# A change to a kernel

A Trainium2 kernel in raw Bass. Each change is traced through the code before it is run; then its result is given, and at the end why.

## The inputs

From the reference program:

~~~python
kernel_name = 'mk_conv_attn_hybrid_d2_conv_nchw256_7611d1'
~~~

The reference program's inputs, by name, type and shape:

~~~text
x: float32 [4, 256, 64, 64]
L0_conv_w_off: float32 [18, 256, 3, 3]
L0_conv_b_off: float32 [18]
L0_conv_w_conv: float32 [256, 256, 3, 3]
L0_conv_gamma: float32 [256]
L0_conv_beta: float32 [256]
L1_attn_w_qkv: float32 [768, 256]
L1_attn_b_qkv: float32 [768]
L1_attn_rel_pos: float32 [8, 127]
L1_attn_w_out: float32 [256, 256]
L1_attn_b_out: float32 [256]
L1_ffn_router_w: float32 [8, 256]
L1_ffn_w1: float32 [8, 256, 256]
L1_ffn_b1: float32 [8, 256]
L1_ffn_w2: float32 [8, 256, 256]
L1_ffn_b2: float32 [8, 256]
~~~

## The kernel

This version passes the check below. Parts that the changes do not touch are left out, as marked.

~~~python
from contextlib import ExitStack
import concourse.bass as bass
from concourse import mybir
F32 = mybir.dt.float32
I32 = mybir.dt.int32
ALU = mybir.AluOpType
ACT = mybir.ActivationFunctionType
AX_X = mybir.AxisListType.X
P = 128
B, C, H, W = 4, 256, 64, 64
HALVES = C // P
N = H * W
TAPS = 9
OFFS = 2 * TAPS
OPAD = 32
PADW = W + 2
ENTRIES = PADW * PADW
CORNERS = 4
CHUNK = 512
IMG_CHUNKS = N // CHUNK
TILES = B * IMG_CHUNKS
PXT = CHUNK // P
# ... lines 23 to 27 left out
E = 8
# ... lines 29 to 31 left out
STEP_TILES = -(-(TOP_K * N + E * (P - 1)) // (P * IMG_CHUNKS))
EXPERT_TILES = STEP_TILES * IMG_CHUNKS
def upto(value, top):
    return value if isinstance(value, int) else value.with_bounds(min_val=0, max_val=top)
def at_least(eng, semaphore, value):
    if not isinstance(value, int) or value > 0:
        eng.wait_ge(semaphore, value)
# ... lines 39 to 48 left out
def sample_table_stage(nc, x, w_off, b_off, table, keep, const):
# ... lines 50 to 52 left out
    ROUNDS = 2
    STATS = N // CHUNK
    x_v = x.rearrange("b (h p) y x -> b p h (y x)", p=P)
    table_v = table.rearrange("(b y x) (s c) -> b y x s c", b=B, y=PADW, s=CORNERS)
    with ExitStack() as ctx:
# ... lines 58 to 64 left out
        padded = sb("padded", [P, HALVES, PADW, PADW])
        tok = sb("tok", [P, 2, GROUP_TILES, C])
        zero = sb("zero", [P, CORNERS * C])
        group = sb("group", [P, P])
        base = sb("base", [P, ROUNDS, PXT, 4, OFFS])
# ... lines 70 to 97 left out
        dve_gate, pool_gate, sp_gate = sem("dve_gate"), sem("pool_gate"), sem("sp_gate")
# ... lines 99 to 117 left out
        def images(eng, body):
            with eng.Fori(0, B // 2 - 1) as pair:
                body(pair, 0, 2)
                body(pair, 1, 2)
            body(B // 2 - 1, 0, 1)
            body(B // 2 - 1, 1, 0)
        @block.sync
        def _(sp):
            sp.dma_start(ident[:, :], const["ident_c"]).then_inc(const_in, 16)
            sp.dma_start(group[:, :], const["group_c"]).then_inc(const_in, 16)
            sp.dma_start(base[:, :, :, :, :].rearrange("p a b c d -> p (a b c d)"),
# ... lines 129 to 141 left out
            for y, s0, s1 in rows:
                for b in range(B):
                    sp.dma_start(tv[b, y, :, s0 * C:s1 * C],
                                 zero[0:PADW, 0:(s1 - s0) * C]).then_inc(border_out, 16)
            for dy in range(2):
                y0 = 1 - dy
                for xx, s0, s1 in ((PADW - 1, 2 * dy, 2 * dy + 2), (0, 2 * dy, 2 * dy + 1),
                                   (PADW - 2, 2 * dy + 1, 2 * dy + 2)):
                    for b in range(B):
                        sp.dma_start(tv[b, y0:y0 + H, xx, s0 * C:s1 * C],
                                     zero[0:H, 0:(s1 - s0) * C]).then_inc(border_out, 16)
            def write_image(pair, par, more):
                b = pair * 2 + par
                image = b if isinstance(b, int) else sp.snap(upto(b, B - 1))
                for g in range(GROUPS):
                    sp.wait_ge(tok_ready, b * (GROUPS * 4) + 4 * (g + 1))
                    sp.sem_inc(sp_gate, 1)
# ... lines 159 to 166 left out
                if more == 2:
                    sp.wait_ge(turned, b * 16 + 16)
                    sp.wait_ge(padded_ready, b * HALVES + HALVES)
                    sp.sem_inc(sp_gate, 1)
                    behind = b + 2 if isinstance(b, int) else sp.snap(upto(b + 2, B - 1))
# ... lines 172 to 174 left out
            for i in range(2):
                sp.wait_ge(table_out[i], 16 * 8 * 2 * B)
            sp.wait_ge(border_out, 16 * 9 * B)
            sp.wait_ge(boff_in, 64)
        @block.gpsimd
        def _(pool):
            pool.memset(boff[:, :], 0.0).then_inc(boff_zero, 1)
            pool.memset(power[:, :], -0.5).then_inc(set_up, 1)
            pool.memset(zero[:, :], 0.0).then_inc(set_up, 1)
            pool.memset(woff[:, :, :, OFFS:OPAD], 0.0).then_inc(set_up, 1)
            pool.memset(padded[:, :, :, :], 0.0).then_inc(set_up, 1)
# ... lines 186 to 189 left out
            def pad_image(pair, par, more):
                b = pair * 2 + par
                at_least(pool, off_ready, b * 2)
                for h in range(HALVES):
                    pool.wait_ge(normed, b * 2 + h + 1)
                    pool.sem_inc(pool_gate, 1)
                    pool.tensor_copy(padded[:, h, 1:H + 1, 1:W + 1],
# ... lines 197 to 202 left out
        def _(dve):
# ... lines 204 to 207 left out
            def normalize(pair, par):
# ... lines 209 to 216 left out
                dve.sem_inc(dve_gate, 1)
# ... lines 218 to 236 left out
            def place_samples(pair, par, more):
# ... lines 238 to 241 left out
                image = upto(b, B - 1)
# ... lines 243 to 246 left out
                for r in range(ROUNDS):
                    here = ps_pos[:, r, :].rearrange("p (q j o) -> p q j o", q=PXT, j=4)[:, :, :, 0:OFFS]
                    dve.wait_ge(off_turned, b * 2 + r + 1)
                    dve.tensor_tensor(pos[:, :, :, :], here, base[:, r, :, :, :], ALU.add).then_inc(pos_taken, 1)
# ... lines 251 to 281 left out
        def _(act):
            act.wait_ge(boff_in, 64)
            def copy_image(pair, par, more):
                b = pair * 2 + par
                for g in range(GROUPS):
                    at_least(act, table_out[g % 2], (b * 2 + g // 2) * 128)
# ... lines 288 to 298 left out
        def _(pe):
# ... lines 300 to 305 left out
            def image(pair, par, more):
# ... lines 307 to 322 left out
                for r in range(ROUNDS):
                    pe.wait_ge(off_kept, b * 2)
                    pe.wait_ge(padded_ready, b * 2 + 2)
                    for h in range(HALVES):
                        for t in range(TAPS):
                            ky, kx = t // 3, t % 3
                            for j in range(4):
                                y = 8 * (4 * r + j) + ky
                                last = pe.matmul(ps_off[OPAD * j:OPAD * (j + 1), r, :], woff[:, h, t, :],
                                                 padded[:, h, y:y + 8, kx:kx + W],
# ... lines 333 to 344 left out
def conv_stage(nc, w_conv, gamma, beta, table, conv, keep):
# ... lines 346 to 356 left out
    with ExitStack() as ctx:
# ... lines 358 to 378 left out
        sp_gate = sem("conv_sp_gate")
# ... lines 380 to 404 left out
        def _(sp):
# ... lines 406 to 412 left out
            with sp.Fori(0, TILES // 2) as k:
                for par in range(2):
                    at = sp.snap(k * (2 * CHUNK) + par * CHUNK)
                    sp.wait_ge(conv_kept, k * 2 + par + 1)
                    sp.sem_inc(sp_gate, 1)
                    sp.dma_start(conv_v[:, :, bass.ds(at, CHUNK)], conv_sb[:, par, :, :])\
# ... lines 419 to 422 left out
        def _(pool):
            pool.memset(power[:, :], -0.5).then_inc(bn_step, 1)
            def step(s, par, k):
                pool.wait_ge(idx_ready, s + 1)
                for g in range(GATHERS):
                    if not isinstance(s, int) or s * GATHERS + g >= RING:
                        pool.wait_ge(mixed, s * GATHERS + g - RING + 1)
                        pool.sem_inc(pool_gate, 1)
                    q, t = slot_of(g)
                    pool.indirect_dma_start(rows[:, g % RING, :], None, table,
                                            bass.IndirectOffsetOnAxis(idx[:, par, q * TAPS + t:q * TAPS + t + 1], 0))\
# ... lines 434 to 438 left out
        def _(act):
            def conv_copy(par, n):
                act.wait_ge(conv_ready, n + 1)
                if not isinstance(n, int) or n >= 2:
                    act.wait_ge(conv_out[par], (n // 2) * 16 if isinstance(n, int) else upto(n >> 1, TILES) * 16)
                act.activation(conv_sb[:, par, :, :].rearrange("p m n -> p (m n)"),
                               ps_conv[:, par, :, :].rearrange("p m n -> p (m n)"), ACT.Copy).then_inc(conv_kept, 1)
            def step(s, par, k):
                act.wait_ge(idx_ready, s + 1)
                def file(n):
                    act.wait_ge(turned, s * NPAIR + n + 1)
                    half, t = n // TAPS, n % TAPS
                    if n == 0 and (not isinstance(s, int) or s >= 2):
# ... lines 452 to 455 left out
                for n in range(NPAIR):
                    for g in (2 * n, 2 * n + 1):
                        q, t = slot_of(g)
                        act.wait_ge(rows_in[g % RING], (s * (GATHERS // RING) + g // RING + 1) * 16)
                        if not isinstance(s, int) or s * NPAIR + n >= MIX:
# ... lines 461 to 466 left out
                    if n == 4 and (not isinstance(s, int) or s >= 2):
# ... lines 468 to 474 left out
        def _(dve):
# ... lines 476 to 484 left out
            def step(s, par, k):
                for n in range(NPAIR):
# ... lines 487 to 504 left out
                    if n == 2:
                        load_indices(upto((s + 1) & (TILES - 1), TILES - 1) if not isinstance(s, int) else s + 1,
                                     1 - par)
                    if n == 6 and (not isinstance(s, int) or s >= 2):
                        count(s - 2, par, s - 2 if isinstance(s, int) else upto(s - 2, TILES - 1))
# ... lines 510 to 526 left out
        def _(pe):
            pe.wait_ge(weights_in, 16 * (TAPS + 2))
            def product(s, par, kc):
                t, h = kc // HALVES, kc % HALVES
                pe.wait_ge(filed, s * NPAIR + TAPS + t + 1)
                if kc == 0 and (not isinstance(s, int) or s >= 2):
# ... lines 533 to 538 left out
            def step(s, par, k):
                for n in range(NPAIR):
                    pe.wait_ge(mixed, s * GATHERS + 2 * n + 2)
                    if not isinstance(s, int) or s * NPAIR + n >= MIX:
# ... lines 543 to 551 left out
                    if not isinstance(s, int) or s >= 1:
# ... lines 553 to 556 left out
def token_stage(nc, x, conv, d, out, keep):
    ident, bn_scale, bn_shift = keep["ident"], keep["bn_scale"], keep["bn_shift"]
    SUBS = CHUNK // P
    STEPS = TILES
    T_STEP, T_IMG = STEP_TILES, EXPERT_TILES
    T_ALL = T_IMG * B
    RING = 3
    assert T_STEP % RING == 0
    HID_LAG, OUT_LAG, STORE_LAG = 1, 2, 4
    SCATTER = 16 * TOP_K * SUBS
    REGION = N + P
    BUFFER = E * REGION
    x_v = x.rearrange("b (h p) y x -> b p h (y x)", p=P)
    conv_v = conv.rearrange("(h p) (b n) -> b p h n", p=P, b=B)
# ... lines 571 to 573 left out
    slots = nc.dram_tensor("slots", (2 * BUFFER, C), F32, kind="Internal").ap()
    results = [nc.dram_tensor(f"results{i}", (T_IMG * P, C), F32, kind="Internal").ap() for i in range(2)]
    base = nc.dram_tensor("firsts", (STEPS, P, SUBS * C), F32, kind="Internal").ap()
    with ExitStack() as ctx:
# ... lines 578 to 603 left out
        zero = sb("c_zero", [P, C])
# ... lines 605 to 637 left out
        place = sb("place", [P, SUBS, E])
# ... lines 639 to 643 left out
        row_hist = sb("row_hist", [P, STEPS, TOP_K * SUBS])
        gate_hist = sb("gate_hist", [P, STEPS, TOP_K * SUBS])
        pad_f = sb("pad_f", [P, E])
        pad_idx = sb("pad_idx", [P, E], I32)
# ... lines 648 to 655 left out
        ids = sb("ids", [1, OUT_LAG + T_ALL + T_STEP + E])
        packing = sb("packing", [1, 2, IMG_CHUNKS + 1, E])
        words_f = sb("words_f", [1, 2, IMG_CHUNKS + 1])
        words = sb("words", [1, 2, STEPS + 1], I32)
        row_in = sb("row_in", [1, T_ALL], I32)
        w1_of = sb("w1_of", [1, T_ALL], I32)
# ... lines 662 to 670 left out
        acc = sb("acc", [P, SUBS, C])
# ... lines 672 to 677 left out
        py = ps("py", [P, CHUNK])
# ... lines 679 to 729 left out
        padded = sem("padded")
        pads_out = sem("pads_out")
        table_order = sem("table_order")
        table_ready = sem("table_ready")
# ... lines 734 to 744 left out
        acc_in = sem("acc_in")
        acc_half = sem("acc_half")
        acc_done = sem("acc_done")
        out_turned = sem("out_turned")
        out_kept = sem("out_kept")
        stored = sem("stored")
        sp_gate, dve_gate, pool_gate = sem("c_sp_gate"), sem("c_dve_gate"), sem("c_pool_gate")
        pe_gate, act_gate = sem("c_pe_gate"), sem("c_act_gate")
# ... lines 753 to 755 left out
        def steps(eng, step, flush=None):
            for img in range(B + 2):
                i0 = img * IMG_CHUNKS
                if img == B + 1 and flush is not None:
                    flush()
                step(i0, 0, img)
                with eng.Fori(0, IMG_CHUNKS // 2 - 1) as k:
                    step(k * 2 + (i0 + 1), 1, img)
                    step(k * 2 + (i0 + 2), 0, img)
                step(i0 + IMG_CHUNKS - 1, 1, img)
        def has_front(i):
            return not isinstance(i, int) or i + 1 < STEPS
        def has_input(i):
            return not isinstance(i, int) or i + 2 < STEPS
        def has_routes(i, att):
            return not (isinstance(i, int) and i == 0) if att else isinstance(i, int) and i == STEPS
        def starts_image(i):
            return isinstance(i, int) and i % IMG_CHUNKS == 0
        def expert_of(eng, m):
            at = m if isinstance(m, int) else upto(m, STEPS)
            loaded = {}
            def who(t, lag):
                w, j = divmod(t - lag + OUT_LAG, E)
                if w not in loaded:
                    at_ap = words[0:1, w, at:at + 1] if isinstance(at, int) else words[0:1, w, bass.ds(at, 1)]
                    loaded[w] = eng.value_load(at_ap, min_val=0, max_val=8 ** E - 1)
                return upto((loaded[w] >> (3 * j)) & (E - 1), E - 1)
            return who
        def stages(img):
            return img < B, 1 <= img <= B, img >= 2
        def columns(eng, i):
            if isinstance(i, int):
                return i % IMG_CHUNKS * CHUNK + SHIFT, (i + 1) % IMG_CHUNKS * CHUNK
            return (eng.snap(upto((i & (IMG_CHUNKS - 1)) * CHUNK + SHIFT, N - BODY)),
# ... lines 790 to 800 stand in the diff
                body, rest = columns(sp, nxt)
                image = nxt // IMG_CHUNKS if isinstance(nxt, int) else sp.snap(upto(nxt >> 3, B - 1))
                at_least(sp, x_turned, turned)
                sp.sem_inc(sp_gate, 1)
                for src, dst in ((x_v, xl), (conv_v, yl)):
                    sp.dma_start(dst[:, par, :, 0:BODY], src[image, :, :, bass.ds(body, BODY)])\
                      .then_inc(loads_in[par], 16)
                    sp.dma_start(dst[:, par, :, BODY:CHUNK], src[image, :, :, bass.ds(rest, REST)])\
                      .then_inc(loads_in[par], 16)
            load(0, 0, 0)
# ... lines 811 to 818 left out
            sp.dma_start(rel.rearrange("p (h k) -> p h k", k=WIN),
                         bass.AP(d["rel_rev"].tensor, 0, [[1, WIN], [2 * WIN - 1, HEADS], [1, WIN]]))\
# ... lines 821 to 831 left out
            load(1, 1, 0)
            for h in range(HALVES):
                rows = slice(h * P, (h + 1) * P)
                sp.dma_start(w2[:, h, :, :], d["w_2"][:, rows, :].rearrange("e p n -> p e n")).then_inc(experts_in, 16)
            sp.dma_start(b1[:, :, :].rearrange("p e h -> p (e h)"), d["b_1"])\
              .then_inc(experts_in, 16)
# ... lines 838 to 845 stand in the diff
                    e = sp.value_load(w1_of[0:1, entry], min_val=0, max_val=E - 1)
                    at_least(sp, hid_ready, g - RING + 1)
# ... lines 848 to 854 stand in the diff
                    else:
                        image = img - 1
                        row = sp.snap(upto((g - image * T_IMG) * P, (T_IMG - 1) * P))
                    sp.wait_ge(y_kept, g + 1)
                    sp.sem_inc(sp_gate, 1)
                    r = (t - STORE_LAG) % RING
                    sp.dma_start(results[image % 2][bass.ds(row, P), :], ys[:, r, :]).then_inc(ys_out[r], 16)
# ... lines 862 to 883 stand in the diff
                    sp.sem_inc(sp_gate, 1)
                    sp.dma_start(base[which, :, :], first[:, :]).then_inc(first_out, 16)
                if com:
                    body, rest = columns(sp, c)
                    sp.wait_ge(out_kept, (c + 1) * 2)
                    sp.sem_inc(sp_gate, 1)
                    sp.dma_start(out_v[img - 2, :, :, bass.ds(body, BODY)], final[:, :, 0:BODY]).then_inc(stored, 16)
# ... lines 891 to 897 stand in the diff
                sp.wait_ge(loads_in[par], 64 * (STEPS // 2 + 1))
            sp.wait_ge(first_out, 16 * STEPS)
            for r in range(RING):
                sp.wait_ge(ys_out[r], 16 * (T_ALL // RING))
        @block.gpsimd
        def _(pool):
# ... lines 904 to 907 left out
            pool.memset(zero[:, :], 0.0).then_inc(tables, 1)
# ... lines 909 to 917 left out
            def scatter(i, par):
                pool.wait_ge(placed, i + 1)
                pool.sem_inc(pool_gate, 1)
                for u in range(SUBS):
                    for k in range(TOP_K):
                        pool.indirect_dma_start(
                            slots, bass.IndirectOffsetOnAxis(scat_idx[:, par, k, u:u + 1], 0),
                            tok[:, par, u, :], None).then_inc(scattered[par], 16)
# ... lines 926 to 941 left out
            add_x(1, 1)
            add_bo(0, 0)
            inverse_root(0, 1)
# ... lines 945 to 958 stand in the diff
                    add_x(i + 2, par)
                if com:
                    if isinstance(c, int) and c % IMG_CHUNKS == 0:
                        all_results(img - 1)
                    pool.wait_ge(cidx_ready, c + 1)
                    pool.sem_inc(pool_gate, 1)
                    for u in range(SUBS):
                        for k in range(TOP_K):
# ... lines 967 to 972 stand in the diff
                    at_least(pool, first_out, i * 16)
                    pool.tensor_tensor(first[:, :], res[:, par, :, :].rearrange("p u c -> p (u c)"),
                                       tok[:, par, :, :].rearrange("p u c -> p (u c)"), ALU.add)\
# ... lines 976 to 982 stand in the diff
                pool.wait_ge(scattered[par], SCATTER * (STEPS // 2))
            pool.wait_ge(pads_out, 16 * E * B)
        @block.scalar
        def _(act):
# ... lines 987 to 991 left out
            def relu(i, par):
                act.wait_ge(loads_in[par], (half_of(i) + 1) * 64)
                for h in range(HALVES):
# ... lines 995 to 1008 stand in the diff
                    e = who(t, HID_LAG)
                    for f in range(HALVES):
                        last = act.activation(hid_t[:, (par + t + 1) % 2, f, :], ph[:, f * P:(f + 1) * P], ACT.Gelu,
                                              bias=b1[:, e, f:f + 1])
                    last.then_inc(hid_kept, 1)
            def keep_x(j):
                act.wait_ge(x_turned, j + 1)
                at_least(act, bo_added, j)
# ... lines 1017 to 1020 left out
            def keep_q(j):
                act.wait_ge(q_ready, j + 1)
                at_least(act, scored, j * SUBS)
# ... lines 1024 to 1046 left out
            keep_q(0)
            keep_k(0)
            keep_x(1)
            def step(i, par, img):
# ... lines 1051 to 1056 stand in the diff
                    exp_scores(i, 0)
                if has_routes(i, att):
                    exp_logits(i - 1)
                if front:
# ... lines 1061 to 1075 stand in the diff
                if front:
                    keep_k(i + 1)
                slot(1)
                if att:
                    keep_probs(i, 0)
                slot(2)
                if att:
                    keep_probs(i, 1)
                slot(3)
                slot(4)
# ... lines 1086 to 1088 left out
                slot(5)
                slot(6)
                if com:
                    for v in range(2):
                        act.wait_ge(out_turned, c * 2 + v + 1)
                        at_least(act, stored, c * 32)
# ... lines 1095 to 1097 left out
                if att and has_input(i):
                    keep_x(i + 2)
                slot(7)
                if att:
                    act.wait_ge(n2_turned, i + 1)
                    act.activation(tok_t[:, :, :].rearrange("p h n -> p (h n)"), ga_all, ACT.Copy).then_inc(n2_kept, 1)
                slot(8)
# ... lines 1105 to 1111 stand in the diff
            dve.wait_ge(weights_in, 16 * WEIGHTS)
            dve.wait_ge(tables, TABLES)
# ... lines 1114 to 1121 stand in the diff
                    at_least(dve, ys_out[r], (m * (T_STEP // RING) + (t - OUT_LAG) // RING) * 16)
                    dve.tensor_tensor(ys[:, r, :], py[:, 0:C], b2[:, who(t, OUT_LAG), :], ALU.add)\
                       .then_inc(y_kept, 1)
            def places(i, par, img):
                def chained(ins):
                    ins.then_inc(place_order, 1)
                    dve.wait_ge(place_order, porder.next(i))
                def over_u(a):
                    return a.unsqueeze(1).broadcast_to([P, SUBS, E])
                def over_e(a):
                    return a[:, :].unsqueeze(2).broadcast_to([P, SUBS, E])
                porder.begin()
                dve.wait_ge(ranked, i + 1)
                before_ = pf[:, 0:SUBS * E].rearrange("p (u e) -> p u e", e=E)
                chained(dve.tensor_tensor(place[:, :, :], before_, over_u(filled[:, :]), ALU.add))
                dve.tensor_tensor(filled[:, :], filled[:, :], pf[:, 64:64 + E], ALU.add)
                chained(dve.tensor_tensor(place[:, :, :], place[:, :, :], over_u(region[:, img % 2, :]), ALU.add))
                chained(dve.tensor_tensor(place[:, :, :], place[:, :, :], sel[:, :, :], ALU.mult))
                dve.tensor_reduce(high[:, :], place[:, :, :], AX_X, ALU.max)
                chained(dve.tensor_reduce(both[:, :], place[:, :, :], AX_X, ALU.add))
                dve.tensor_tensor(is_high[:, :, :], place[:, :, :], over_e(high), ALU.is_equal)
                chained(dve.tensor_tensor(both[:, :], both[:, :], high[:, :], ALU.subtract))
                chained(dve.tensor_tensor(sel[:, :, :], sel[:, :, :], is_high[:, :, :], ALU.subtract))
                hist = i if isinstance(i, int) else upto(i, STEPS - 1)
                dve.tensor_tensor(weighed[:, :, :], is_high[:, :, :], comb[:, :, :], ALU.mult)
                chained(dve.tensor_tensor(comb[:, :, :], sel[:, :, :], comb[:, :, :], ALU.mult))
                dve.tensor_reduce(gate_hist[:, hist, 0:SUBS], weighed[:, :, :], AX_X, ALU.add)
                dve.tensor_reduce(gate_hist[:, hist, SUBS:2 * SUBS], comb[:, :, :], AX_X, ALU.add)
                at_least(dve, scattered[par], half_of(i) * SCATTER)
                for k, rows in enumerate((high, both)):
                    dve.tensor_copy(row_hist[:, hist, k * SUBS:(k + 1) * SUBS], rows[:, :])
                    last = dve.tensor_scalar(scat_idx[:, par, k, :], rows[:, :], -1.0, None, ALU.add)
                last.then_inc(placed, 1)
                porder.end()
            def tile_table(img):
# ... lines 1157 to 1162 left out
                at_least(dve, pads_out, 16 * E * img)
                dve.tensor_tensor(pad_f[:, :], filled[:, :], row_id[:, :], ALU.add)
                chained(dve.tensor_scalar(gap[:, :], filled[:, :], float(P - 1), None, ALU.add))
                dve.tensor_scalar(pad_idx[:, :], pad_f[:, :], first_row, None, ALU.add).then_inc(padded, 1)
# ... lines 1167 to 1184 left out
                own = ids[:, OUT_LAG + img * T_IMG:OUT_LAG + (img + 1) * T_IMG]
# ... lines 1186 to 1196 left out
                for w in range(2):
                    for j in range(IMG_CHUNKS + 1):
# ... lines 1199 to 1202 left out
                n = img * IMG_CHUNKS
                dve.tensor_copy(words[:, :, n:n + IMG_CHUNKS + 1], words_f[:, :, :]).then_inc(table_ready, 1)
# ... lines 1205 to 1211 left out
            def norm_stats(nth, j, rows, ordered):
# ... lines 1213 to 1215 left out
                dve.sem_inc(dve_gate, 1)
# ... lines 1217 to 1262 left out
            def shift(i, v):
                last_step = isinstance(i, int) and i % IMG_CHUNKS == IMG_CHUNKS - 1
# ... lines 1265 to 1294 left out
            def route(i):
                dve.wait_ge(route_exp, i + 1)
                routed_on(i, dve.tensor_reduce(rsum[:, :], rexp[:, :, :], AX_X, ALU.add))
                routed_on(i, dve.reciprocal(rsum[:, :], rsum[:, :]))
                routed_on(i, dve.tensor_tensor(rprob[:, :, :], rexp[:, :, :], over_e(rsum), ALU.mult))
                mine = rprob[:, :, :].unsqueeze(3).broadcast_to([P, SUBS, E, E])
                other = rprob[:, :, :].unsqueeze(2).broadcast_to([P, SUBS, E, E])
                before_ = lower[:, :].rearrange("p (e f) -> p e f", f=E).unsqueeze(1).broadcast_to([P, SUBS, E, E])
                routed_on(i, dve.tensor_tensor(same[:, :, :, :], other, mine, ALU.is_equal))
                dve.tensor_tensor(more[:, :, :, :], other, mine, ALU.is_gt)
                routed_on(i, dve.tensor_tensor(same[:, :, :, :], same[:, :, :, :], before_, ALU.mult))
                routed_on(i, dve.tensor_tensor(more[:, :, :, :], more[:, :, :, :], same[:, :, :, :], ALU.add))
                routed_on(i, dve.tensor_reduce(rank[:, :, :], more[:, :, :, :], AX_X, ALU.add))
                routed_on(i, dve.tensor_scalar(sel[:, :, :], rank[:, :, :], 1.5, None, ALU.is_lt))
                routed_on(i, dve.tensor_tensor(chosen[:, :, :], sel[:, :, :], rprob[:, :, :], ALU.mult))
                routed_on(i, dve.tensor_reduce(rsum[:, :], chosen[:, :, :], AX_X, ALU.add))
                routed_on(i, dve.tensor_scalar(rsum[:, :], rsum[:, :], 1e-12, None, ALU.max))
                routed_on(i, dve.reciprocal(rsum[:, :], rsum[:, :]))
                dve.tensor_tensor(comb[:, :, :], chosen[:, :, :], over_e(rsum), ALU.mult).then_inc(comb_ready, 1)
                rorder.end()
            def step(i, par, img):
# ... lines 1316 to 1331 stand in the diff
                if com:
                    which = c if isinstance(c, int) else upto(c, STEPS - 1)
                    dve.tensor_copy(cgate[:, par, :], gate_hist[:, which, :])
                    mine = (P, TOP_K * SUBS, E)
                    ins = dve.tensor_tensor(region_of[:, :, :], row_hist[:, which, :].unsqueeze(2).broadcast_to(mine),
# ... lines 1337 to 1340 left out
                                      shrink[:, img % 2, :].unsqueeze(1).broadcast_to(mine), ALU.mult)\
                       .then_inc(cidx_order, 1)
                    dve.wait_ge(cidx_order, 3 * c + 2)
                    dve.tensor_reduce(shift_by[:, :], region_of[:, :, :], AX_X, ALU.add).then_inc(cidx_order, 1)
# ... lines 1345 to 1359 stand in the diff
                if front:
# ... lines 1361 to 1368 stand in the diff
                    dve.wait_ge(acc_in, (c + 1) * 16)
                    for u in range(SUBS):
                        dve.wait_ge(got_in[u], (c + 1) * 32)
                        dve.scalar_tensor_tensor(acc[:, u, :], got[:, 0, u, :], cgate[:, par, u:u + 1], acc[:, u, :],
                                                 ALU.mult, ALU.add).then_inc(acc_half, 1)
                    for u in range(SUBS):
                        dve.wait_ge(acc_half, c * SUBS + u + 1)
                        dve.scalar_tensor_tensor(acc[:, u, :], got[:, 1, u, :], cgate[:, par, SUBS + u:SUBS + u + 1],
                                                 acc[:, u, :], ALU.mult, ALU.add).then_inc(acc_done, 1)
                slot(5)
# ... lines 1379 to 1382 left out
                slot(6)
                if att:
                    at_least(dve, scattered[par], half_of(i) * SCATTER)
                    normalize(1, i, res[:, par, :, :], lambda u: tok[:, par, u, :], n2_ready)
                    border.end()
                slot(7)
                if att and has_input(i):
                    first_stats(i + 2)
                if routes and not new_image:
                    places(i - 1, 1 - par, img)
                slot(8)
                if att and has_input(i):
                    first_norm(i + 2)
# ... lines 1396 to 1402 stand in the diff
            pe.wait_ge(weights_in, 16 * WEIGHTS)
            pe.matmul(ga[:, 0, :], flip, rel, start=True, stop=True).then_inc(bias_turned, 1)
            pe.wait_ge(tables, TABLES)
# ... lines 1406 to 1420 stand in the diff
                    r = (t - HID_LAG) % RING
                    for f in range(HALVES):
                        for h in range(HALVES):
# ... lines 1424 to 1430 stand in the diff
                    e = who(t, OUT_LAG)
                    for f in range(HALVES):
                        last = pe.matmul(py[:, 0:C], hid_t[:, (par + t) % 2, f, :], w2[:, f, e, :],
                                         start=(f == 0), stop=(f == HALVES - 1))
                    last.then_inc(y_ready, 1)
            def turn_x(j, par):
                pe.wait_ge(summed, j + 1)
                at_least(pe, v_kept, j)
# ... lines 1439 to 1486 left out
            def count_before(i):
                pe.wait_ge(comb_ready, i + 1)
                chosen_by = sel[:, :, :].rearrange("p u e -> p (u e)")
                pe.matmul(pf[:, 0:SUBS * E], strict[:, :], chosen_by, start=True, stop=False)
                for u in range(1, SUBS):
                    pe.matmul(pf[:, u * E:SUBS * E], ones[:, :], chosen_by[:, 0:(SUBS - u) * E],
                              start=False, stop=(u == SUBS - 1))
                for u in range(SUBS):
                    last = pe.matmul(pf[:, 64:64 + E], ones[:, :], sel[:, u, :], start=(u == 0), stop=(u == SUBS - 1))
                last.then_inc(ranked, 1)
# ... lines 1497 to 1500 left out
            make_v(0)
            turn_x(1, 1)
            def step(i, par, img):
# ... lines 1504 to 1509 stand in the diff
                    at_least(pe, n2_kept, i)
                    score(i, 0)
                if front:
                    turn_normed(i + 1)
                    make_q(i + 1)
                if att:
# ... lines 1516 to 1532 stand in the diff
                slot(1)
                if att:
                    pe.wait_ge(shifted, 2 * i + 2)
                    turn_probs(i, 0)
                slot(2)
# ... lines 1538 to 1543 stand in the diff
                    pe.wait_ge(p_kept, (i + 1) * SUBS)
                    pe.wait_ge(v_kept, i + 1)
                    for w in range(WINS):
                        for g in range(PAIRS):
# ... lines 1548 to 1554 left out
                slot(5)
# ... lines 1556 to 1563 left out
                slot(6)
                if com:
                    for v in range(2):
                        pe.wait_ge(acc_done, c * SUBS + 2 * v + 2)
                        at_least(pe, out_kept, c * 2 + v)
                        if routes:
                            pe.wait_ge(placed if new_image else route_in, i)
                        for h in range(HALVES):
                            for u in (2 * v, 2 * v + 1):
                                at = h * 256 + (u % 2) * P
                                last = turn(pf[:, at:at + P], acc[:, u, h * P:(h + 1) * P])
                        last.then_inc(out_turned, 1)
                if att and has_input(i):
                    turn_x(i + 2, par)
                slot(7)
                if routes and not new_image:
                    if com:
                        pe.wait_ge(out_kept, (c + 1) * 2)
                    count_before(i - 1)
# ... lines 1583 to 1588 left out
                slot(8)
                if att:
                    pe.wait_ge(n2_kept, i + 1)
                    if com:
                        pe.wait_ge(out_kept, (c + 1) * 2)
                    if routes:
                        pe.wait_ge(placed, i)
                    for u in range(SUBS):
                        for h in range(HALVES):
                            last = pe.matmul(pf[:, 128 + u * E:128 + (u + 1) * E], tok_t[:, h, u * P:(u + 1) * P],
                                             wr[:, h, :], start=(h == 0), stop=(h == HALVES - 1))
                    last.then_inc(routed, 1)
# ... lines 1601 to 1607 stand in the diff
        "ident": ctx.enter_context(nc.sbuf_tensor("ident", [P, P], F32)),
        "bn_scale": ctx.enter_context(nc.sbuf_tensor("bn_scale", [P, HALVES], F32)),
        "bn_shift": ctx.enter_context(nc.sbuf_tensor("bn_shift", [P, HALVES], F32)),
    }
def gather_buffers(nc, ctx):
    return {
        "idx_all": ctx.enter_context(nc.sbuf_tensor("idx_all", [P, B, 2, 4, PXT, TAPS], I32)),
        "wts_all": ctx.enter_context(nc.sbuf_tensor("wts_all", [P, B, 2, 4, PXT, TAPS, CORNERS], F32)),
    }
def constants():
# ... lines 1618 to 1621 left out
    base = np.zeros((P, 2, PXT, 4, TAPS, 2), np.float32)
    base[..., 0] = 2 * (16 * r + 4 * j + q) + p // W + t // 3 - 1
    base[..., 1] = p % W + t % 3 - 1 + 0 * (r + q + j)
# ... lines 1625 to 1632 left out
    return {
# ... lines 1634 to 1641 left out
        "base_c": base.reshape(P, -1),
# ... lines 1643 to 1646 left out
def build(nc, d, out):
    with ExitStack() as ctx:
        table = nc.dram_tensor("table", (B * ENTRIES, CORNERS * C), F32, kind="Internal").ap()
        conv = nc.dram_tensor("conv_raw", (C, B * N), F32, kind="Internal").ap()
# ... lines 1651 to 1684 left out
def kernel(**inputs):
# ... lines 1686 to 1691 left out
    out = nc.dram_tensor("out", (B, C, H, W), F32, kind="ExternalOutput").ap()
# ... lines 1693 to 1695 left out
~~~

## The check

Each version is built for the chip and then run in the instruction-level simulator with its race detector on. The run must end, and the outputs must be finite and agree with the reference within bounds. A version can fail by a data race, a semaphore race, a deadlock, NaN or inf, wrong values, a read of memory that it has not written, or a refusal by the build. The simulator fills memory that was never written with NaN and refuses most reads of bytes that still belong to an earlier tile.

## Change 1, to the kernel above

~~~diff
--- before.py
+++ after.py
@@ -790,11 +790,15 @@
                     eng.snap(upto(((i + 1) & (IMG_CHUNKS - 1)) * CHUNK, N - REST)))
         def half_of(i):
             return i // 2 if isinstance(i, int) else upto(i >> 1, STEPS)
-        def tile(m, t, lag):
+        def tile(m, t, lag, old=False):
             g = m * T_STEP + t - lag
-            if isinstance(m, int) and not 0 <= g < T_ALL:
+            if isinstance(m, int) and (not 0 <= g < T_ALL or m % IMG_CHUNKS == 0 and old != (t < lag)):
                 return None
             return g
+        def due(t, i):
+            if not starts_image(i) or i >= STEPS:
+                return (t,)
+            return {6: (0, 1, 2, 3), 7: (4, 5), 8: (6, 7, 8)}.get(t, ())
         @block.sync
         def _(sp):
             def load(nxt, par, turned):
@@ -838,8 +842,8 @@
             sp.dma_start(b2[:, :, :].rearrange("p e n -> p (e n)"), d["b_2"].partition_broadcast(P))\
               .then_inc(experts_in, 16)
             load(2, 0, 1)
-            def expert_slot(m, t, img):
-                g = tile(m, t, 0)
+            def expert_slot(m, t, img, old=False):
+                g = tile(m, t, 0, old)
                 if g is not None:
                     entry = slice(g, g + 1) if isinstance(g, int) else bass.ds(upto(g, T_ALL - 1), 1)
                     row = sp.value_load(row_in[0:1, entry], min_val=0, max_val=2 * BUFFER - P)
@@ -848,7 +852,7 @@
                     sp.sem_inc(sp_gate, 1)
                     sp.dma_start(xs[:, t % RING, :], slots[bass.ds(row, P), :]).then_inc(xs_in[t % RING], 16)
                     sp.dma_start(w1[:, t % RING, :, :], w1_v[e, :, :, :]).then_inc(xs_in[t % RING], 16)
-                g = tile(m, t, STORE_LAG)
+                g = tile(m, t, STORE_LAG, old)
                 if g is not None:
                     if isinstance(g, int):
                         image, row = g // T_IMG, g % T_IMG * P
@@ -862,22 +866,25 @@
             def step(i, par, img):
                 att, exp, com = stages(img)
                 m, c = i - IMG_CHUNKS, i - 2 * IMG_CHUNKS
+                if exp and starts_image(i):
+                    for t in range(STORE_LAG):
+                        expert_slot(m, t, img, old=True)
+                if att and has_input(i):
+                    load((i + 3) & (STEPS - 1), 1 - par, i + 2)
+                if com:
+                    which = c if isinstance(c, int) else sp.snap(upto(c, STEPS - 1))
+                    at_least(sp, out_turned, c * 2)
+                    sp.sem_inc(sp_gate, 1)
+                    sp.dma_start(acc[:, :, :].rearrange("p u c -> p (u c)"), base[which, :, :]).then_inc(acc_in, 16)
                 if exp and isinstance(m, int) and m % IMG_CHUNKS == 0:
                     sp.wait_ge(table_ready, img)
                     for half in range(2):
                         sp.wait_ge(scattered[half], SCATTER * (IMG_CHUNKS // 2) * img)
                     sp.wait_ge(pads_out, 16 * E * img)
                     sp.sem_inc(sp_gate, 1)
-                if com:
-                    which = c if isinstance(c, int) else sp.snap(upto(c, STEPS - 1))
-                    at_least(sp, out_turned, c * 2)
-                    sp.sem_inc(sp_gate, 1)
-                    sp.dma_start(acc[:, :, :].rearrange("p u c -> p (u c)"), base[which, :, :]).then_inc(acc_in, 16)
                 for t in range(T_STEP):
                     if exp:
                         expert_slot(m, t, img)
-                    if t == 1 and att and has_input(i):
-                        load((i + 3) & (STEPS - 1), 1 - par, i + 2)
                 if att:
                     which = i if isinstance(i, int) else sp.snap(upto(i, STEPS - 1))
                     sp.wait_ge(first_ready, i + 1)
@@ -891,7 +898,7 @@
                     sp.dma_start(out_v[img - 2, :, :, bass.ds(rest, REST)], final[:, :, BODY:CHUNK]).then_inc(stored, 16)
             def flush():
                 for t in range(STORE_LAG):
-                    expert_slot(STEPS, t, B + 1)
+                    expert_slot(STEPS, t, B + 1, old=True)
             steps(sp, step, flush)
             sp.wait_ge(stored, 32 * STEPS)
             for par in range(2):
@@ -945,14 +952,6 @@
             def step(i, par, img):
                 att, exp, com = stages(img)
                 c = i - 2 * IMG_CHUNKS
-                new_image = isinstance(i, int) and i % IMG_CHUNKS == 0
-                if new_image and exp:
-                    scatter(i - 1, 1 - par)
-                if exp and isinstance(i, int) and i % IMG_CHUNKS == 0:
-                    pool.wait_ge(padded, img)
-                    for e in range(E):
-                        pool.indirect_dma_start(slots, bass.IndirectOffsetOnAxis(pad_idx[:, e:e + 1], 0),
-                                                zero[:, :], None).then_inc(pads_out, 16)
                 if att and has_front(i):
                     add_bo(i + 1, 1 - par)
                 if att and has_input(i):
@@ -967,6 +966,13 @@
                             pool.indirect_dma_start(got[:, k, u, :], None, results[img % 2],
                                                     bass.IndirectOffsetOnAxis(cidx[:, par, k * SUBS + u:k * SUBS + u + 1], 0))\
                                 .then_inc(got_in[u], 16)
+                if starts_image(i) and exp:
+                    scatter(i - 1, 1 - par)
+                if exp and isinstance(i, int) and i % IMG_CHUNKS == 0:
+                    pool.wait_ge(padded, img)
+                    for e in range(E):
+                        pool.indirect_dma_start(slots, bass.IndirectOffsetOnAxis(pad_idx[:, e:e + 1], 0),
+                                                zero[:, :], None).then_inc(pads_out, 16)
                 if att:
                     inverse_root(1, i)
                     pool.wait_ge(n2_ready, i + 1)
@@ -976,7 +982,7 @@
                         .then_inc(first_ready, 1)
                     if has_input(i):
                         inverse_root(0, i + 2)
-                    if not new_image:
+                    if not starts_image(i):
                         scatter(i - 1, 1 - par)
             steps(pool, step)
             for par in range(2):
@@ -995,14 +1001,14 @@
                     last = act.activation(yl[:, par, h, :], yl[:, par, h, :], ACT.Relu,
                                           bias=bn_shift[:, h:h + 1], scale=bn_scale[:, h:h + 1])
                 last.then_inc(relued, 1)
-            def expert_slot(m, t, par, who):
-                g = tile(m, t, 0)
+            def expert_slot(m, t, par, who, old=False):
+                g = tile(m, t, 0, old)
                 if g is not None:
                     act.wait_ge(xs_turned, g + 1)
                     at_least(act, hid_ready, g - 1)
                     act.activation(xs_t[:, (par + t) % 2, :, :].rearrange("p h n -> p (h n)"), pt[:, 0:C],
                                    ACT.Copy).then_inc(xs_kept, 1)
-                g = tile(m, t, HID_LAG)
+                g = tile(m, t, HID_LAG, old)
                 if g is not None:
                     act.wait_ge(hid_ready, g + 1)
                     at_least(act, y_ready, g - 1)
@@ -1051,6 +1057,21 @@
                 att, exp, com = stages(img)
                 front = att and has_front(i)
                 m, c = i - IMG_CHUNKS, i - 2 * IMG_CHUNKS
+                who = expert_of(act, m) if exp else None
+                if exp and starts_image(i):
+                    for t in range(OUT_LAG):
+                        expert_slot(m, t, par, who, old=True)
+                    who = None
+                def slot(place):
+                    nonlocal who
+                    if not exp:
+                        return
+                    for t in due(place, i):
+                        if who is None:
+                            act.wait_ge(table_ready, img)
+                            act.sem_inc(act_gate, 1)
+                            who = expert_of(act, m)
+                        expert_slot(m, t, par, who)
                 if front:
                     keep_normed(i + 1)
                 if att:
@@ -1061,15 +1082,6 @@
                     keep_q(i + 1)
                 if att and has_input(i):
                     relu(i + 2, par)
-                who = None
-                if exp:
-                    if isinstance(m, int) and m % IMG_CHUNKS == 0:
-                        act.wait_ge(table_ready, img)
-                        act.sem_inc(act_gate, 1)
-                    who = expert_of(act, m)
-                def slot(t):
-                    if exp:
-                        expert_slot(m, t, par, who)
                 slot(0)
                 if att:
                     exp_scores(i, 1)
@@ -1105,7 +1117,7 @@
             def flush():
                 who = expert_of(act, STEPS)
                 for t in range(OUT_LAG):
-                    expert_slot(STEPS, t, 0, who)
+                    expert_slot(STEPS, t, 0, who, old=True)
             steps(act, step, flush)
         @block.vector
         def _(dve):
@@ -1114,8 +1126,8 @@
             dve.wait_ge(experts_in, 16 * EXPERTS)
             forder, border = Tally(FRONT_K), Tally(BACK_K)
             rorder, porder, torder = Tally(ROUTE_K), Tally(PLACE_K), Tally(TABLE_K)
-            def expert_slot(m, t, par, who):
-                g = tile(m, t, OUT_LAG)
+            def expert_slot(m, t, par, who, old=False):
+                g = tile(m, t, OUT_LAG, old)
                 if g is not None:
                     dve.wait_ge(y_ready, g + 1)
                     r = (t - OUT_LAG) % RING
@@ -1316,16 +1328,27 @@
                 att, exp, com = stages(img)
                 front = att and has_front(i)
                 m, c = i - IMG_CHUNKS, i - 2 * IMG_CHUNKS
+                who = expert_of(dve, m) if exp else None
+                if exp and starts_image(i):
+                    for t in range(OUT_LAG):
+                        expert_slot(m, t, par, who, old=True)
+                    who = None
+                def slot(place):
+                    nonlocal who
+                    if not exp:
+                        return
+                    for t in due(place, i):
+                        if who is None:
+                            dve.wait_ge(table_ready, img)
+                            dve.sem_inc(dve_gate, 1)
+                            who = expert_of(dve, m)
+                        expert_slot(m, t, par, who)
                 if att:
                     border.begin()
                     shift(i, 0)
                 routes, new_image = has_routes(i, att), starts_image(i)
                 if routes:
                     take_logits(i - 1)
-                if routes and new_image:
-                    route(i - 1)
-                    places(i - 1, 1 - par, img - 1)
-                    tile_table(img - 1)
                 if att:
                     divide(i, 0)
                     shift(i, 1)
@@ -1345,15 +1368,6 @@
                     dve.wait_ge(cidx_order, 3 * c + 3)
                     dve.tensor_tensor(cidx[:, par, :], row_hist[:, which, :], shift_by[:, :], ALU.subtract)\
                        .then_inc(cidx_ready, 1)
-                who = None
-                if exp:
-                    if isinstance(m, int) and m % IMG_CHUNKS == 0:
-                        dve.wait_ge(table_ready, img)
-                        dve.sem_inc(dve_gate, 1)
-                    who = expert_of(dve, m)
-                def slot(t):
-                    if exp:
-                        expert_slot(m, t, par, who)
                 slot(0)
                 if att:
                     divide(i, 1)
@@ -1361,8 +1375,11 @@
                     keep_k(i + 1)
                 slot(1)
                 slot(2)
-                if routes and not new_image:
+                if routes:
                     route(i - 1)
+                if routes and new_image:
+                    places(i - 1, 1 - par, img - 1)
+                    tile_table(img - 1)
                 slot(3)
                 slot(4)
                 if com:
@@ -1396,7 +1413,7 @@
             def flush():
                 who = expert_of(dve, STEPS)
                 for t in range(OUT_LAG):
-                    expert_slot(STEPS, t, 0, who)
+                    expert_slot(STEPS, t, 0, who, old=True)
             steps(dve, step, flush)
         @block.tensor
         def _(pe):
@@ -1406,15 +1423,15 @@
             pe.wait_ge(experts_in, 16 * EXPERTS)
             def turn(dst, src):
                 return pe.matmul(dst, src, ident[:, :], is_transpose=True, start=True, stop=True)
-            def expert_slot(m, t, par, who):
-                g = tile(m, t, 0)
+            def expert_slot(m, t, par, who, old=False):
+                g = tile(m, t, 0, old)
                 if g is not None:
                     pe.wait_ge(xs_in[t % RING], (m * (T_STEP // RING) + t // RING + 1) * 32)
                     at_least(pe, xs_kept, g)
                     for h in range(HALVES):
                         last = turn(pt[:, h * P:(h + 1) * P], xs[:, t % RING, h * P:(h + 1) * P])
                     last.then_inc(xs_turned, 1)
-                g = tile(m, t, HID_LAG)
+                g = tile(m, t, HID_LAG, old)
                 if g is not None:
                     pe.wait_ge(xs_kept, g + 1)
                     at_least(pe, hid_kept, g)
@@ -1424,7 +1441,7 @@
                             last = pe.matmul(ph[:, f * P:(f + 1) * P], w1[:, r, h, f * P:(f + 1) * P],
                                              xs_t[:, (par + t + 1) % 2, h, :], start=(h == 0), stop=(h == HALVES - 1))
                     last.then_inc(hid_ready, 1)
-                g = tile(m, t, OUT_LAG)
+                g = tile(m, t, OUT_LAG, old)
                 if g is not None:
                     pe.wait_ge(hid_kept, g + 1)
                     at_least(pe, y_kept, g)
@@ -1504,6 +1521,21 @@
                 att, exp, com = stages(img)
                 front = att and has_front(i)
                 m, c = i - IMG_CHUNKS, i - 2 * IMG_CHUNKS
+                who = expert_of(pe, m) if exp else None
+                if exp and starts_image(i):
+                    for t in range(OUT_LAG):
+                        expert_slot(m, t, par, who, old=True)
+                    who = None
+                def slot(place):
+                    nonlocal who
+                    if not exp:
+                        return
+                    for t in due(place, i):
+                        if who is None:
+                            pe.wait_ge(table_ready, img)
+                            pe.sem_inc(pe_gate, 1)
+                            who = expert_of(pe, m)
+                        expert_slot(m, t, par, who)
                 if att:
                     pe.wait_ge(k_kept_act, i + 1)
                     pe.wait_ge(k_kept_dve, i + 1)
@@ -1516,17 +1548,6 @@
                     pe.wait_ge(shifted, 2 * i + 1)
                     score(i, 1)
                 routes, new_image = has_routes(i, att), starts_image(i)
-                if routes and new_image:
-                    count_before(i - 1)
-                who = None
-                if exp:
-                    if isinstance(m, int) and m % IMG_CHUNKS == 0:
-                        pe.wait_ge(table_ready, img)
-                        pe.sem_inc(pe_gate, 1)
-                    who = expert_of(pe, m)
-                def slot(t):
-                    if exp:
-                        expert_slot(m, t, par, who)
                 slot(0)
                 if front:
                     make_k(i + 1)
@@ -1538,6 +1559,8 @@
                 if att:
                     pe.wait_ge(p_kept, i * SUBS + 2)
                     turn_probs(i, 1)
+                if routes and new_image:
+                    count_before(i - 1)
                 slot(3)
                 slot(4)
                 if att:
@@ -1601,7 +1624,7 @@
             def flush():
                 who = expert_of(pe, STEPS)
                 for t in range(OUT_LAG):
-                    expert_slot(STEPS, t, 0, who)
+                    expert_slot(STEPS, t, 0, who, old=True)
             steps(pe, step, flush)
 def keep_buffers(nc, ctx):
     return {
~~~

### Trace

1. Hunks in order.
- `tile` gains `old`; at int m with m % 8 == 0 it splits t < lag from t >= lag. `due(t, i)` is new and maps slot places to tile numbers.
- SP `expert_slot` takes `old`. SP `step` runs old slots first, then `load` (xl, yl), then the acc load, then the table waits. SP `flush` uses `old=True`.
- Pool: `scatter(i - 1)` and the pad scatters move after the `got` gathers.
- ACT, DVE and PE: `expert_slot` takes `old`; `slot` waits `table_ready` lazily at the first due tile; the flushes use `old=True`.
- DVE: `route`, `places` and `tile_table` at a new image move from before `divide(i, 0)` to after `slot(2)`.
- PE: `count_before(i - 1)` at a new image moves from before `slot(0)` to after `turn_probs(i, 1)`, which follows `slot(2)`.

2. Constants. B = 4, N = 4096, IMG_CHUNKS = 8, TILES = STEPS = 32. With E = 8, and TOP_K = 2 as `mine`/`high`/`both` and the `for k, rows` pair suggest, STEP_TILES = ceil((8192 + 1016) / 1024) = 9, matching the slots 0 to 8. Then T_IMG = 72 and T_ALL = 288. `steps` runs img 0 to 5; the first step of each image has int i = 0, 8, 16, 24, 32, 40.

3. `tile` by hand. `and` binds tighter than `or`, so the split applies only inside the m % 8 == 0 term. At m = 0, old=True, g is negative and None comes back. At m = 8, lag 2, old: t = 0 gives g = 72 + 0 - 2 = 70 and t = 1 gives 71; without old, t = 2 gives 72. At m = 32 the flush takes 286 and 287. Loop steps have m % 8 in 1 to 6, so no non-int case needs the split. Each g is served exactly once and in order.

4. Is `words` read before it is written, or overwritten while read, by the old slots? At m = 8 the old `who` loads words[.., 0, 8], written by `tile_table(0)` through `words[:, :, n:n + IMG_CHUNKS + 1]` (0 to 8). `tile_table(1)` writes 8 to 16 later, at i = 16. PE loads in its old slots before `count_before`, whose `ranked` increment DVE awaits in `places`. ACT loads before `exp_logits`, which `route` depends on through `route_exp`. At m = 0 the lazy `who` never loads. This place is ordered by `dve.wait_ge(ranked, i + 1)` and `dve.wait_ge(route_exp, i + 1)`.

5. i = 8 (img 1, m = 0), tracing table production. `due(0, 8)` to `due(5, 8)` are empty, because `starts_image(8)` holds and 8 < 32. So PE passes slots 0 to 2 with no table wait and runs `count_before(7)`. DVE passes slots 0 to 2, runs `route(7)`, `places(7, 1, 0)` and `tile_table(0)`, so `table_ready` = 1. Slots 6, 7 and 8 then wait for `table_ready` >= 1 and run tiles 0 to 3, 4 to 5, 6 to 8. i = 16 and 24 go the same way with 2 and 3.

6. Could SP or Pool close a cycle at i = 8, 16 or 24? SP first issues the old tiles, the x/conv load and the acc load, then waits `table_ready`, `scattered`, `pads_out`. Pool issues the gathers on `cidx_ready`, which DVE raises before `slot(0)`. It then waits `placed` and `padded`, which DVE raises after `slot(2)` without any tile of the new image. DVE reads `got_in` and `acc_in` after `slot(4)`, and both were issued without the new table. `inverse_root(1, i)` comes on Pool after the pad scatters, while DVE's `normalize(1, ...)` follows `slot(6)`. Its tiles need `pads_out`, which Pool issued earlier. The printed order is consistent; the body of `all_results` is left out.

7. `pf` use by the moved `count_before`: it writes columns 0 to 71. The com transposes over `pf` at `slot(6)` come afterwards, behind `pe.wait_ge(placed if new_image else route_in, i)`, so DVE has finished `places` reading `pf` by then. Before it, `take_logits(i - 1)` reads columns 128 upwards of that tensor; PE's `comb_ready` wait follows DVE's `route`, which comes after `take_logits` in DVE's queue and through the `route_exp` chain. A bank overlap is not exposed here.

8. i = 32, the last step with `exp`. `stages(4)` gives att = `4 < 4` = False, exp = True, com = True; m = 24, c = 16. `has_routes(32, False)` returns `isinstance(i, int) and i == STEPS`, True, and `new_image` is True. So image 3's table must be built in this step: `tile_table(img - 1)` = `tile_table(3)`.
Does `due` hold the tiles back here as at 8, 16 and 24? Its first line is `if not starts_image(i) or i >= STEPS: return (t,)`. 32 >= 32 holds, so `due(0, 32)` = (0,).

9. DVE at i = 32. The old tiles run first and then `who = None`. After `take_logits(31)` and the `cidx` work comes `slot(0)`: t = 0, `who is None`, so `dve.wait_ge(table_ready, img)` asks for 4. That wait precedes `expert_slot`, so it is issued even though `tile(24, 0, OUT_LAG)` returns None.
The visible increment of `table_ready` is the `words` copy in `tile_table`, `.then_inc(table_ready, 1)`. It ran at i = 8, 16, 24, for a value of 3. The fourth is `tile_table(3)`, which stands on the same queue after `slot(2)`. DVE waits for an increment that only its own later instruction makes.

10. Could another increment supply the fourth? SP, ACT, DVE and PE all wait for `table_ready` >= img with one increment per image, and the version before ran `tile_table(img - 1)` immediately ahead of that wait. An extra increment in left-out lines would let those waits pass a table early; none is printed.
PE closes a second, independent cycle: its `slot(0)` at i = 32 also waits `table_ready` >= 4, while `count_before(31)` comes after `slot(2)`. Even if DVE got through, `places` waits `ranked` >= 32, which PE raises in that `count_before`.
ACT's `slot(0)` holds the same wait after `exp_logits(31)`, so it is merely a victim.

11. The Trainium skill's hang guide names an unsatisfiable set of semaphore waits as a usual cause of a kernel-level hang; this is such a set, fixed by program order and independent of timing.

12. Weighing. Steps 3 to 7 show no earlier race or bad read in printed code. The self-wait on DVE and the matching one on PE at i = 32 occur on every schedule, before outputs are complete. The forecast is that images 0 to 2 get through their table switch and the kernel then stops at i = 32 with `table_ready` at 3, waited for at 4: a deadlock.

Verdict before the run: it deadlocks (chance of passing: 3 in 100).

### Result

The version deadlocked.

~~~text
DeadlockException: Deadlock detected!
simulate(): machine quiescent with 5 timeline(s) still parked — deadlock:
  Core 0: DVE waits for an instruction of its own.
  The program has branches, so an instruction said to be still to come may never run.
  Core 0: DVE is stuck at I-24668 (EventSemaphore, just before kernel.py:781): table_ready (Sem212) is 3 and must be >= 4. DVE I-24805 (TensorCopy, kernel.py:1216) would add 1, but comes 85 instructions after this wait, on the same engine.
  Core 0: PL is stuck at I-13974 (EventSemaphore, just before kernel.py:930): placed (Sem206) is 31 and must be >= 32. DVE I-24743 (TensorScalarPtr, kernel.py:1165) would add 1, but comes 39 instructions after I-24668, where DVE is stuck.
  Core 0: PE is stuck at I-32611 (EventSemaphore, just before kernel.py:1425): table_ready (Sem212) is 3 and must be >= 4. DVE I-24805 (TensorCopy, kernel.py:1216) would add 1, but comes 85 instructions after I-24668, where DVE is stuck.
  Core 0: ACT is stuck at I-18077 (EventSemaphore, just before kernel.py:1009): table_ready (Sem212) is 3 and must be >= 4. DVE I-24805 (TensorCopy, kernel.py:1216) would add 1, but comes 85 instructions after I-24668, where DVE is stuck.
  Core 0: SP is stuck at I-11257 (EventSemaphore, just before kernel.py:849): table_ready (Sem212) is 3 and must be >= 4. DVE I-24805 (TensorCopy, kernel.py:1216) would add 1, but comes 85 instructions after I-24668, where DVE is stuck.
~~~

## Trying a fix

Steps 8 to 10 found this. At i = 32 the `i >= STEPS` clause of `due` gives `slot(0)` tile 0, so DVE, PE and ACT stop with `table_ready` at 3 and 4 needed. DVE I-24805 comes 85 instructions later. The tiles must wait for places 6 to 8; `exp` excludes i = 40.

~~~diff
--- before.py
+++ after.py
@@ -797,5 +797,5 @@
             return g
         def due(t, i):
-            if not starts_image(i) or i >= STEPS:
+            if not starts_image(i):
                 return (t,)
             return {6: (0, 1, 2, 3), 7: (4, 5), 8: (6, 7, 8)}.get(t, ())
~~~

At i = 32, places 0 to 5 are now empty, so `count_before(31)`, `route(31)`, `places` and `tile_table(3)` run before the first wait for 4. All nine tiles still run once, because `slot(6)` to `slot(8)` are unconditional. The order is that of i = 16 and 24, which completed, minus attention. Pool's wait for `placed` >= 32 is then met too. What remains is a fault in left-out lines, or a late one in image 3 or the flush that the deadlock hid. Chance of passing: 84 in 100.

The patched version passed the check.

The pass confirms that the fourth table now gets built at i = 32, and no later fault appeared in image 3 or the flush; the patched version was not run on a chip. The patch cures the fault, since the wait now follows its own producer. It leaves places 0 to 5 of that step without new tiles. Only places 0 to 2 had to be emptied for this fault: on DVE `slot(3)` already stands after `tile_table(img - 1)`, and on PE after `count_before(i - 1)`. So "The tiles must wait for places 6 to 8" in the try asks for more than the fault requires; it takes over the mapping of i = 8, 16 and 24.

## Why change 1 failed

A wait must not stand ahead of the only increment that can satisfy it on the same queue, nor ahead of work on which that increment depends. The rule comes from the code and the message. In the kernel before the change, `tile_table(img - 1)` and `count_before(i - 1)` stood ahead of the wait. The Trainium skill's PSUM page makes VectorE's queue strict FIFO, so a chip would hang too (not run).

The trace in hindsight. The forecast was right by the right cause. Steps 8 and 9 decided it: `due(0, 32)` = (0,) and a wait for 4 with the count at 3.
Step 4, "At m = 0 the lazy `who` never loads": false beyond the old tiles that step asks about; on ACT, `slot(6)` at m = 0 reaches t = 1, where g = 0 and `who(t, HID_LAG)` loads. The old tiles do load nothing there.
Step 10, "immediately ahead of that wait": false for DVE, where the `cidx` work stood between.
Step 8, "the last step with `exp`": false; `exp` holds through image 4, i = 32 to 39, and 32 is only its first step.
Step 3, "At m = 0, old=True, g is negative": true only for t < lag; with lag 0, or t = 1 at lag 1, g is not negative and the split gives the None.
Step 7, "columns 0 to 71": the printed matmuls write 0 to 31 and 64 to 71.
None of these alters the finding. Step 7's columns for `take_logits` rest on left-out lines. The result settles step 10's doubt: no other increment supplied the fourth. The pass of the patched version shows that PE's second cycle went with the same line, as its slots use `due` too.

To carry over. When a producer is moved later in a step and its consumers are deferred by a condition, evaluate that condition on every step where the producer runs, including the drain step after the last input.
